# A change to a kernel

A Trainium2 kernel in raw Bass. Each change is traced through the code before it is run; then its result is given, and at the end why.

## The inputs

The reference program's inputs, by name, type and shape:

~~~text
x: float32 [16, 64, 256]
ctx_2048: float32 [16, 64, 256]
mask_BxS2_bk0: bool [16, 64]
g_xattn: float32 [2]
g_ffn: float32 [2]
L0_xattn_w: float32 [256]
L0_xattn_u: float32 [256]
L0_ffn_w_gate_up: float32 [2048, 256]
L0_ffn_w_proj: float32 [256, 1024]
L1_ffn_weight: float32 [256, 256]
L1_ffn_weight_scale: float32 []
L1_ffn_bias: float32 [256]
~~~

## The kernel

This version passes the check below. Parts that the changes do not touch are left out, as marked.

~~~python
from contextlib import ExitStack
import concourse.bass as bass
from concourse import mybir
from concourse.alu_op_type import AluOpType as ALU
ACT = mybir.ActivationFunctionType
AX_X = mybir.AxisListType.X
F32 = mybir.dt.float32
BF16 = mybir.dt.bfloat16
FP16 = mybir.dt.float16
U16 = mybir.dt.uint16
U32 = mybir.dt.uint32
U8 = mybir.dt.uint8
P = 128
LN_EPS = 1e-5
RMS_EPS = 2.0 ** -23
GROUP = 64
SCALE_MIN = 1e-8
WARM_UP = 10
WARM_LAST = 6
WARM_TURN = 8
BONUS_CAP = 60.0
FP8_MAX = 448.0
# ... lines 23 to 25 left out
MASKED = 1e30
def gated_blocks(nc, x, ctx_in, mask, g_xattn, g_ffn, w_decay, u_bonus, w_gate_up, w_proj,
                 w_lin, w_lin_scale, b_lin, out):
    B, T, C = x.shape
    H = w_proj.shape[1]
    NTOK = B * T
    TILES = NTOK // P
    CHUNKS = 2
    TPC = TILES // CHUNKS
    CT = TPC * P
    BPC = B // CHUNKS
    CH = C // P
    HT = H // P
    RG = 4
    PAIRS = 6
    UNITS = 2 * TILES
    PARTS = [(0, 2), (2, 2), (4, 2), (6, 1), (7, 1)]
    LOW_DVE = 8
    TANH_FROM = 11
    SPACE = [6, 7, 4, 5, 0]
    LAST = [(0, 2), (2, 2), (4, 2), (6, 1), (7, 1)]
    LAST_BANK = [1, 2, 3, 6, 5]
    X_PARTS = [(0, 2), (2, 2), (4, 2), (6, 2)]
    XN_BANKS = [(2, 3), (6, 7)]
    GU_PAIRS = 4
    QUANT_ORDER = [0, 1, 4, 2, 3, 5]
    SCALE_ROWS = 24
    SCALE_ROW = [0, 8, 4, 12, 16, 20]
    BLOCKS = SCALE_ROWS // 2
    WARM_FRONT = 6
    WARM_ROWS = 16
    GUARD_ROWS = 65
    X_PIECES = [(0, 2), (2, 4), (4, 8)]
    WQ_GATE, WQ_UP, WQ_PROJ = [1, 4], [2, 5], [3, 6]
    assert (C, T, H, CT) == (256, 64, 1024, 512)
    with ExitStack() as ctx:
        def sb(name, shape, dt=F32):
            return ctx.enter_context(nc.sbuf_tensor(name, shape, dt))
        def sem(name):
            return ctx.enter_context(nc.semaphore(name))
        ps = ctx.enter_context(nc.psum_tensor("ps", [P, 8, 512], F32))
        xs = sb("xs", [P, TILES, C])
# ... lines 68 to 74 left out
        wabs = sb("wabs", [P, PAIRS, 1024], BF16)
        wscale = sb("wscale", [P, PAIRS, 1024], BF16)
        wmask = sb("wmask", [P, 2, 1024], BF16)
        wsign = sb("wsign", [P, 2, 1024], BF16)
        ident = sb("ident", [P, P])
        sign_bits = sb("sign_bits", [P, 1], U32)
        group_sum = sb("group_sum", [P, BLOCKS, SCALE_ROWS], BF16)
        group_spread = sb("group_spread", [SCALE_ROWS, BLOCKS, P], BF16)
        neg_bf = sb("neg_bf", [P, P], BF16)
        scales = sb("scales", [SCALE_ROWS, 512], BF16)
        scale_max = sb("scale_max", [16, 1])
        wu_row = sb("wu_row", [2, C])
        gate_row = sb("gate_row", [1, 5])
        dec_ones = sb("dec_ones", [P, BPC * (T + 1)])
        minus_half = sb("minus_half", [P, TPC])
        t_row = sb("t_row", [GUARD_ROWS, CT], BF16)
        ngrow = sb("ngrow", [1, C])
        ngres = sb("ngres", [1, C])
        ngres2 = sb("ngres2", [1, C], BF16)
# ... lines 94 to 99 left out
        tg = sb("tg", [P, 4])
# ... lines 101 to 105 left out
        stats = sb("stats", [P, TILES, 6])
        mv = sb("mv", [P, 4, TILES, 2])
# ... lines 108 to 137 left out
        E = sb("E", [P, TILES, P])
# ... lines 139 to 156 left out
        ET = wp_raw[:, 0, :]
# ... lines 158 to 162 left out
        res = xs
        in_x = [sem("in_x0"), sem("in_x1"), sem("in_x2")]
# ... lines 165 to 175 left out
        rest_ready = sem("rest_ready")
# ... lines 177 to 181 left out
        ident_ready = sem("ident_ready")
        const_ready = sem("const_ready")
        group_0 = sem("group_0")
        spread_0 = sem("spread_0")
        group_ready = sem("group_ready")
        edges_ready = sem("edges_ready")
        dec_0 = sem("dec_0")
        dec_ready = sem("dec_ready")
        cols_ready = sem("cols_ready")
        decay_exp = sem("decay_exp")
        tg_ready = sem("tg_ready")
        guard_rows = sem("guard_rows")
        GV_ready = sem("GV_ready")
        vT_ready = sem("vT_ready")
        kT_ready = sem("kT_ready")
        ctxT_ready = sem("ctxT_ready")
        G_ready = sem("G_ready")
        den_ready = sem("den_ready")
        ln_den = sem("ln_den")
        inv_ready = sem("inv_ready")
        scan_ready = sem("scan_ready")
# ... lines 203 to 207 left out
        y_ready = sem("y_ready")
        yT_ready = sem("yT_ready")
        res_ready = [sem(f"res_ready{i}") for i in range(4)]
        mv_ready = [sem(f"mv_ready{i}") for i in range(4)]
        ve_ready = sem("ve_ready")
        rstd_ready = [sem(f"rstd_ready{i}") for i in range(4)]
        xn_ready = [sem(f"xn_ready{i}") for i in range(4)]
        xn_ready_act = sem("xn_ready_act")
        own_v = sem("own_v")
# ... lines 217 to 262 left out
        wl_f = sem("wl_f")
# ... lines 264 to 282 left out
        ROW_GROUPS = [0, 2, 1, 3]
        def unit(n):
            if n < 2 * TPC:
                return n % TPC, n // TPC
            return n // 2, n % 2
        def proj_at(i):
            bank = (4, 4, 5, 5, 4, 4, 5, 0)[i]
            o = 0 if i >= 6 else (i % 2) * C
            return ps[:, bank, o:o + C]
        def xn_bank(k):
            return ps[:, XN_BANKS[k // 2][k % 2], :].rearrange("p (c t) -> p c t", c=CH)
        def part_tile(q, j):
            o = (j % 2) * C
            return ps[:, SPACE[q], o:o + C]
        def by_half(a):
            return a.rearrange("p (c t) -> p c t", c=CH)
        def last_tokens(k):
            first, n = LAST[k]
            return slice(first * P, (first + n) * P)
        def xqt_block(k):
            return xqt[:, :, last_tokens(k)]
        def xqa_block(k):
            return xqa[:, :, last_tokens(k)]
        def xq_block(k):
            return xq[:, :, last_tokens(k)]
# ... lines 308 to 329 left out
        def _(pool):
            own = [0]
            def link(ins):
                own[0] += 1
                ins.then_inc(own_p, 1)
                pool.wait_ge(own_p, own[0])
# ... lines 336 to 351 left out
            def power_and_shift(stage, first, n, count):
                tiles = slice(first, first + n)
                pool.wait_ge(mv_ready[stage], count)
                link(pool.tensor_scalar(ve[:, stage, tiles], mv[:, stage, tiles, 1], LN_EPS, 1.0, ALU.add, ALU.mult))
                pool.tensor_tensor(rstd[:, stage, tiles], ve[:, stage, tiles], minus_half[:, 0:n],
                                   ALU.pow).then_inc(rstd_ready[stage], 1)
                link(pool.tensor_scalar(nmean[:, tiles], mv[:, stage, tiles, 0], -1.0, 0.0, ALU.mult, ALU.add))
                pool.wait_ge(rstd_ready[stage], count)
                pool.tensor_tensor(shift[:, tiles], nmean[:, tiles], rstd[:, stage, tiles],
                                   ALU.mult).then_inc(shift_ready, 1)
            def power(stage, first, n, count):
                tiles = slice(first, first + n)
                pool.wait_ge(mv_ready[stage], count)
                link(pool.tensor_scalar(ve[:, stage, tiles], mv[:, stage, tiles, 1], LN_EPS, 1.0, ALU.add, ALU.mult))
                pool.tensor_tensor(rstd[:, stage, tiles], ve[:, stage, tiles], minus_half[:, 0:n],
                                   ALU.pow).then_inc(rstd_ready[stage], 1)
# ... lines 368 to 370 left out
            pool.wait_ge(tg_ready, 2)
            pool.tensor_tensor(wls_tg[:, :], wls[:, :], tg[:, 3:4], ALU.mult).then_inc(wls_ready, 1)
            def weight_part(n):
                if n == 0:
                    pool.wait_ge(wl_f, 1)
                    ins = pool.tensor_scalar(wl_parts[:, 0, :, :], wl[:, :, :], 1.0, 0.0, ALU.mult, ALU.add)
                elif n == 1:
                    ins = pool.tensor_tensor(wl_res[:, 0, :, :], wl[:, :, :], wl_parts[:, 0, :, :], ALU.subtract)
                elif n == 2:
                    ins = pool.tensor_scalar(wl_parts[:, 1, :, :], wl_res[:, 0, :, :], 1.0, 0.0, ALU.mult, ALU.add)
                else:
                    ins = pool.tensor_tensor(wl_parts[:, 2, :, :], wl_res[:, 0, :, :], wl_parts[:, 1, :, :], ALU.subtract)
                ins.then_inc(wl_ready, 1)
            def mean_square(q):
                first, n = PARTS[q]
                tiles = slice(first, first + n)
                pool.wait_ge(sq_ready, 2 * (first + n) + (2 if q == 0 else 0))
                link(pool.tensor_tensor(msum[:, tiles], ssq[:, 0, tiles], ssq[:, 1, tiles], ALU.add))
                link(pool.tensor_scalar(msq[:, tiles], msum[:, tiles], 1.0 / H, rms_eps[:, 0:1], ALU.mult, ALU.add))
                link(pool.tensor_tensor(rinv[:, tiles], msq[:, tiles], minus_half[:, 0:n], ALU.pow))
                pool.tensor_scalar(rcoef[:, tiles], rinv[:, tiles], tg[:, 2:3], 0.0, ALU.mult,
                                   ALU.add).then_inc(rms_ready, 1)
# ... lines 393 to 399 left out
            pool.wait_ge(in_bias, 16)
            pool.tensor_scalar(bias_g[:, :], bias_bc[:, :], tg[:, 3:4], 0.0, ALU.mult, ALU.add).then_inc(bias_ready, 1)
            for n in range(4):
                if n > 0:
# ... lines 404 to 416 left out
        def _(act):
            act.dma_start(wu_row[0:1, :], w_decay.rearrange("(a c) -> a c", a=1)).then_inc(in_wu, 16)
            act.dma_start(wu_row[1:2, :], u_bonus.rearrange("(a c) -> a c", a=1)).then_inc(in_wu, 16)
            act.dma_start(gate_row[:, 0:2], g_xattn.rearrange("(a c) -> a c", a=1)).then_inc(in_gates, 16)
            act.dma_start(gate_row[:, 2:4], g_ffn.rearrange("(a c) -> a c", a=1)).then_inc(in_gates, 16)
            act.dma_start(gate_row[:, 4:5], w_lin_scale.rearrange("(a c) -> a c", a=1)).then_inc(in_gates, 16)
            act.preload_act_table_set("exp_and_others")
            act.wait_ge(gates_ps, 1)
            act.activation(tg[:, :], ps[:, 6, 0:4], ACT.Tanh).then_inc(tg_ready, 1)
            act.activation(wls[:, :], ps[:, 6, 4:5], ACT.Copy, scale=-1.0).then_inc(tg_ready, 1)
            act.preload_act_table_set("natural_log_exp_and_others")
            act.wait_ge(cols_ready, 2)
            act.activation(exp_out[:, :], exp_in[:, :], ACT.Exp).then_inc(decay_exp, 1)
            act.wait_ge(dec_0, 2)
            act.wait_ge(decay_exp, 1)
            for c in range(CH):
                act.activation(dec[:, c, :], dec_ones[:, :], ACT.Copy, scale=decay[:, c:c + 1]).then_inc(dec_ready, 1)
            def front_values(h):
                for c in range(CH):
                    act.wait_ge(vT_ready, CH * h + c + 1)
                    act.activation(ctxT[:, c, h * CT:(h + 1) * CT], ps[:, 2 + c, :], ACT.Copy).then_inc(ctxT_ready, 1)
            def front_keys(h):
                if h == 0:
                    act.wait_ge(edges_ready, 1)
                for c in range(CH):
                    k = CH * h + c
                    kps = ps[:, c, :].rearrange("p (b t) -> p b t", t=T)
                    act.wait_ge(kT_ready, k + 1)
                    act.activation(kv[:, k, 0, :, 1:T + 1], kps, ACT.Exp).then_inc(G_ready, 1)
            def invert(k):
                act.wait_ge(den_ready, k + 1)
                act.activation(den[:, k, :], den[:, k, :], ACT.Ln).then_inc(ln_den, 1)
                act.wait_ge(ln_den, k + 1)
                act.activation(den[:, k, :], den[:, k, :], ACT.Exp, scale=-1.0).then_inc(inv_ready, 1)
            def ln_apply(stage, first, n, count):
                act.wait_ge(shift_ready, count)
                for i in range(first, first + n):
                    ins = act.activation(xn[:, i, :], res[:, i, :], ACT.Identity, scale=rstd[:, stage, i:i + 1],
                                         bias=shift[:, i:i + 1])
                ins.then_inc(xn_ready_act, 1)
            def weights_in(p):
                act.wait_ge(wT_ps, p + 1)
                act.activation(wT[:, p, :], ps[:, 4 + 2 * (p % 2):6 + 2 * (p % 2), :].rearrange("p a b -> p (a b)"), ACT.Copy).then_inc(wT_ready, 1)
            def rest_in(n):
                p = QUANT_ORDER[n]
                act.wait_ge(rest_ps, n + 1)
                act.activation(wscale[:, p, :].rearrange("p (a b) -> p a b", a=2), ps[:, 6:8, :],
                               ACT.Copy).then_inc(rest_ready, 1)
            def xn_high(k):
                h, o = X_PARTS[k][0] // TPC, (X_PARTS[k][0] % TPC) * P
                act.wait_ge(xnT_ps, k + 1)
                act.activation(xhi[:, h, :, o:o + 2 * P], xn_bank(k), ACT.Copy).then_inc(xhi_ready, 1)
            def xn_low(k):
                h, o = X_PARTS[k][0] // TPC, (X_PARTS[k][0] % TPC) * P
                act.wait_ge(xleft_ps, k + 1)
                act.activation(xlo[:, h, :, o:o + 2 * P], xn_bank(k), ACT.Copy).then_inc(xlo_ready, 1)
            front_values(0)
            front_keys(0)
            weights_in(0)
            weights_in(1)
            front_values(1)
            weights_in(2)
            weights_in(3)
            invert(0)
            front_keys(1)
            weights_in(4)
            weights_in(5)
            invert(1)
            rest_in(0)
            rest_in(1)
            invert(2)
            ln_apply(1, 0, TPC // 2, 1)
            xn_high(0)
            xn_high(1)
            xn_low(0)
            xn_low(1)
            invert(3)
            act.preload_act_table_set("silu_and_others")
            def silu(n):
                act.wait_ge(gate_ps, n + 1)
                if n >= 2:
                    act.wait_ge(h_ready, n - 1)
                if n < TANH_FROM:
                    act.activation(sil[:, n % 2, :], ps[:, 0, :], ACT.Silu).then_inc(sil_ready, 1)
                else:
                    act.activation(sil[:, n % 2, :], ps[:, 0, :], ACT.Tanh, scale=0.5).then_inc(th_ready, 1)
            def square(n):
                i, f = unit(n)
                act.wait_ge(h_ready, n + 1)
                act.activation(sq[:, n % 2, :], hbuf[:, n % 2, :], ACT.Square, accum_out=ssq[:, f, i:i + 1]).then_inc(sq_ready, 1)
            def h_high(n):
                act.wait_ge(hT_ps, n + 1)
                act.activation(hhi[:, n % 2, :], ps[:, 3, :], ACT.Copy).then_inc(hhi_ready, 1)
            def h_low(n):
                act.wait_ge(left_ps, n + 1)
                act.activation(hlo[:, n % 2, :], ps[:, 3, :], ACT.Copy).then_inc(hlo_ready, 1)
            def linear_weight():
                act.wait_ge(wlT_ps, 1)
                act.wait_ge(wls_ready, 1)
                act.activation(wl[:, :, :].rearrange("p c o -> p (c o)"), ps[:, 7, :], ACT.Copy,
                               scale=wls_tg[:, 0:1]).then_inc(wl_f, 1)
            def channels_in(out, q, ps_sem, done):
                first, n = PARTS[q]
                act.wait_ge(ps_sem, q + 1)
                act.activation(out[:, :, first * P:(first + n) * P],
                               ps[:, SPACE[q], 0:CH * n * P].rearrange("p (c t) -> p c t", c=CH), ACT.Copy).then_inc(done, 1)
            def softmax_exp(q):
                first, n = PARTS[q]
                act.wait_ge(scs_ready, q + 1)
                act.wait_ge(E_0, 1)
                for s in range(2):
                    r = slice(64 * s, 64 * s + 64)
                    act.activation(E[r, first:first + n, 64 * s:64 * s + 64], scs[r, first:first + n, :],
                                   ACT.Exp).then_inc(E_ready, 1)
            def attn_in(q):
                first, n = PARTS[q]
                act.wait_ge(ET_ps, q + 1)
                act.activation(ET[:, first * P:(first + n) * P], ps[:, SPACE[q], 0:n * P], ACT.Copy).then_inc(ET_ready, 1)
            for n in range(UNITS):
                if n == TANH_FROM:
# ... lines 537 to 590 left out
            def magnitude(k, scale):
                act.activation(xqa_block(k), xn3T[:, :, last_tokens(k)], ACT.Abs, scale=scale[:, 0:1]).then_inc(xqa_ready, 1)
            def scaled(k):
                act.activation(xqt_block(k), xn3T[:, :, last_tokens(k)], ACT.Copy, scale=finv[:, 0:1]).then_inc(xqv_ready, 1)
# ... lines 595 to 604 left out
        def _(pe):
            def front_values(h):
                pe.wait_ge(in_ctx[h], 16)
                for c in range(CH):
                    if h > 0:
                        pe.wait_ge(ctxT_ready, CH * (h - 1) + c + 1)
                    for i in range(TPC):
                        t = pe.transpose(ps[:, 2 + c, i * P:(i + 1) * P],
                                         ctx_sb[:, h * TPC + i, c * P:(c + 1) * P], ident[:, :])
                    t.then_inc(vT_ready, 1)
            def front_keys(h):
# ... lines 616 to 619 left out
                for c in range(CH):
# ... lines 621 to 625 left out
                    mm = pe.matmul(ps[:, c, :], ngparts[0:GUARD_ROWS, c * P:(c + 1) * P], t_row[0:GUARD_ROWS, :],
                                   start=False, stop=True, skip_group_check=True)
                    mm.then_inc(kT_ready, 1)
            def weight_transposes(p):
                if p < GU_PAIRS:
# ... lines 631 to 646 left out
            def weight_sums(p):
                if p == 0:
                    pe.wait_ge(wT_ready, PAIRS)
                    pe.wait_ge(group_ready, 2)
                pe.wait_ge(wabs_ready, p + 1)
                for a in range(2):
                    mm = pe.matmul(ps[0:SCALE_ROWS, 6, :], group_sum[:, SCALE_ROW[p] // 2 + a, :],
                                   wabs[:, p, a * 512:(a + 1) * 512], start=(p == 0 and a == 0),
                                   stop=(p == PAIRS - 1 and a == 1), skip_group_check=True)
                mm.then_inc(wsum_ps, 1)
            def weight_rest(n):
                p = QUANT_ORDER[n]
                if n == 0:
                    pe.wait_ge(wT_ready, PAIRS)
                    pe.wait_ge(spread_ready, 1)
                    pe.wait_ge(neg_ready, 2)
                else:
                    pe.wait_ge(rest_ready, n)
                pe.wait_ge(wsc_ready, 1)
                pe.wait_ge(wabs_ready, p + 1)
                for a in range(2):
                    bank = 6 + a
                    pe.matmul(ps[:, bank, :], group_spread[:, SCALE_ROW[p] // 2 + a, :], scales[:, :],
                              start=True, stop=False)
                    mm = pe.matmul(ps[:, bank, :], neg_bf[:, :], wabs[:, p, a * 512:(a + 1) * 512], start=False, stop=True)
                mm.then_inc(rest_ps, 1)
            def spread_scales():
                pe.wait_ge(scale_max_ready, 1)
                t = pe.transpose(ps[:, 4, 0:16], scale_max[:, :].broadcast_to([16, P]), ident[0:16, 0:16])
                t.then_inc(gspread_ps, 1)
            def spread_greatest():
                pe.wait_ge(xn3T_ready, 2)
                pe.wait_ge(amax_ready, 1)
                pe.transpose(ps[:, 7, 0:P], amax1[:, :].broadcast_to([P, P]), ident[:, :]).then_inc(aspread_ps, 1)
            def y_back(h):
                pe.wait_ge(y_ready, CH * (h + 1))
                if h == 0:
                    pe.wait_ge(ctxT_ready, CHUNKS * CH)
                else:
                    pe.wait_ge(rest_ready, PAIRS)
                    pe.wait_ge(wl_f, 1)
                for i in range(TPC):
                    for c in range(CH):
                        o = (i % 2) * C + c * P
                        t = pe.transpose(ps[:, XN_BANKS[h][i // 2], o:o + P], y[:, CH * h + c, i * P:(i + 1) * P], ident[:, :])
                    if i % 2:
                        t.then_inc(yT_ready, 1)
            def ffn_in(k):
                first, n = X_PARTS[k]
                bank = XN_BANKS[k // 2][k % 2]
                pe.wait_ge(res_ready[1], (1, 1, 2, 3)[k])
                if k == 0:
                    pe.wait_ge(xn_ready_act, 1)
                else:
                    pe.wait_ge(xn_ready[1], k)
                for c in range(CH):
                    for i in range(n):
                        o = (c * n + i) * P
                        t = pe.matmul(ps[:, bank, o:o + P], xn[:, first + i, c * P:(c + 1) * P], ident[:, :],
                                      start=(c == 0 and i == 0), stop=False, is_transpose=True, skip_group_check=True)
                t.then_inc(xnT_ps, 1)
            def ffn_in_left(k):
                first, n = X_PARTS[k]
                h, o = first // TPC, (first % TPC) * P
                pe.wait_ge(xhi_ready, k + 1)
                pe.matmul(xn_bank(k), neg_ident[:, :], xhi[:, h, :, o:o + n * P], start=False, stop=True,
                          skip_group_check=True).then_inc(xleft_ps, 1)
            def channel_major(stage, q, ready):
                first, n = PARTS[q]
                if stage == 2:
                    pe.wait_ge(xn_ready[2], q + 1)
                    if q < 2:
                        pe.wait_ge(xlo_ready, q + 3)
                elif q < 2:
                    pe.wait_ge(xn_ready_act, q + 2)
                else:
                    pe.wait_ge(xn_ready[3], q - 1)
                for c in range(CH):
                    for i in range(n):
                        o = (c * n + i) * P
                        t = pe.transpose(ps[:, SPACE[q], o:o + P], xn[:, first + i, c * P:(c + 1) * P], ident[:, :])
                t.then_inc(ready, 1)
            def products(n, up):
                i, f = unit(n)
                h, o = i // TPC, (i % TPC) * P
                bank = 1 + n % 2 if up else 0
                for c in range(CH):
                    w = wT[:, 2 * f + up, c * 512:(c + 1) * 512]
                    pe.matmul(ps[:, bank, :], xhi[:, h, c, o:o + P], w, start=(c == 0), stop=False)
                    mm = pe.matmul(ps[:, bank, :], xlo[:, h, c, o:o + P], w, start=False, stop=(c == CH - 1))
                return mm
            def gate(n):
                if n == 0:
                    pe.wait_ge(G_ready, CHUNKS * CH)
                    pe.wait_ge(xlo_ready, 2)
                    pe.wait_ge(wq_ready, WQ_GATE[0])
                if n == TPC:
                    pe.wait_ge(wq_ready, WQ_GATE[1])
                if n == 2 * TPC:
                    pe.wait_ge(xlo_ready, 3)
                if n == 3 * TPC:
                    pe.wait_ge(xlo_ready, 4)
                if n >= 1:
                    pe.wait_ge(sil_ready, n)
                products(n, 0).then_inc(gate_ps, 1)
            def up(n):
                if n == 0:
                    pe.wait_ge(wq_ready, WQ_UP[0])
                if n == TPC:
                    pe.wait_ge(wq_ready, WQ_UP[1])
                if n >= 2:
                    pe.wait_ge(h_ready, n - 1)
                products(n, 1).then_inc(up_ps, 1)
            def h_back(n):
                pe.wait_ge(h_ready, n + 1)
                if n >= 1:
                    pe.wait_ge(hlo_ready, n)
                for j in range(4):
                    t = pe.matmul(ps[:, 3, j * P:(j + 1) * P], hbuf[:, n % 2, j * P:(j + 1) * P], ident[:, :],
                                  start=(j == 0), stop=False, is_transpose=True, skip_group_check=True)
                t.then_inc(hT_ps, 1)
            def h_left(n):
                pe.wait_ge(hhi_ready, n + 1)
                pe.matmul(ps[:, 3, :], neg_ident[:, :], hhi[:, n % 2, :], start=False, stop=True,
                          skip_group_check=True).then_inc(left_ps, 1)
            def project(n):
                i, f = unit(n)
                if n == 0:
                    pe.wait_ge(gmax_done, 1)
                    pe.wait_ge(wT_ready, PAIRS)
                    pe.wait_ge(wq_ready, WQ_PROJ[0])
                if n == TPC:
                    pe.wait_ge(wq_ready, WQ_PROJ[1])
                if n == 8:
                    pe.wait_ge(res_ready[2], 1)
                if n == 12:
                    pe.wait_ge(res_ready[2], 2)
                if n == 14:
                    pe.wait_ge(sil_ready, UNITS)
# ... lines 786 to 792 left out
                if f == 1:
                    mm.then_inc(proj_ps, 1)
            def scores(q):
                first, n = PARTS[q]
                pe.wait_ge(qT_ready, q + 1)
                for i in range(n):
                    for s in range(2):
                        r = (first + i) * P + 64 * s
                        for c in range(CH):
                            mm = pe.matmul(ps[64 * s:64 * s + 64, SPACE[q], i * T:(i + 1) * T],
                                           qT[:, c, r:r + 64], ctxT[:, c, r:r + 64],
                                           start=(c == 0), stop=(c == CH - 1))
                mm.then_inc(sc_ps, 1)
            def probs_back(q):
                first, n = PARTS[q]
                pe.wait_ge(E_ready, 2 * (q + 1))
                pe.wait_ge(sc_read, q + 1)
                for i in range(n):
                    t = pe.transpose(ps[:, SPACE[q], i * P:(i + 1) * P], E[:, first + i, :], ident[:, :])
                t.then_inc(ET_ps, 1)
            def attend(q):
                first, n = PARTS[q]
                pe.wait_ge(ET_ready, q + 1)
                for i in range(n):
                    mm = pe.matmul(part_tile(q, i), ET[:, (first + i) * P:(first + i + 1) * P],
                                   ctx_sb[:, first + i, :], start=True, stop=True)
                mm.then_inc(att_ps, 1)
            def linear_weight():
                pe.wait_ge(in_wlin, 16)
                pe.wait_ge(rest_ready, PAIRS)
                for c in range(CH):
                    for o in range(2):
                        t = pe.transpose(ps[:, 7, c * C + o * P:c * C + (o + 1) * P],
                                         wlin_raw[:, o, c * P:(c + 1) * P], ident[:, :])
                t.then_inc(wlT_ps, 1)
            def residual_back(k):
                first, n = LAST[k]
                pe.wait_ge(res_ready[3], k + 1)
                if k == 0:
                    pe.wait_ge(bias_ready, 1)
# ... lines 833 to 842 left out
                for i in range(n):
                    pe.matmul(ps[:, LAST_BANK[k], i * C:(i + 1) * C], ident[:, :], res[:, first + i, :], start=False,
                              stop=False, skip_group_check=True)
            def keep_warm(n, bank, data):
                if bank == 7:
                    pe.wait_ge(xn3T_ready, 2)
                if bank == 4:
                    pe.wait_ge(xn3T_ready, 3)
                for _ in range(n):
                    pe.matmul(ps[:, bank, :], neg_bf[:, :], data[:, 0, 0:512], start=True, stop=True)
            pe.wait_ge(ident_ready, 1)
            for _ in range(WARM_ROWS):
                pe.transpose(ps[:, 7, 0:P], ident[:, :], ident[:, :])
# ... lines 856 to 867 left out
            pe.wait_ge(cols_ready, 2)
            pe.wait_ge(tg_ready, 2)
            weight_transposes(0)
            weight_transposes(1)
            front_values(1)
            weight_transposes(2)
            weight_transposes(3)
            front_keys(1)
            weight_transposes(4)
            weight_transposes(5)
            pe.wait_ge(neg_ready, 2)
            pe.wait_ge(wabs_ready, 1)
            pe.wait_ge(G_ready, CHUNKS * CH)
            keep_warm(WARM_FRONT, 0, wabs)
            for p in range(PAIRS):
                weight_sums(p)
            y_back(0)
            weight_rest(0)
            weight_rest(1)
            spread_scales()
            ffn_in(0)
            ffn_in(1)
            ffn_in_left(0)
            ffn_in_left(1)
            weight_rest(2)
            for n in range(UNITS + 2):
# ... lines 894 to 972 left out
        def _(dve):
            own = [0]
            def step(ins):
                own[0] += 1
                ins.then_inc(own_v, 1)
                return own[0]
            def after(count):
                dve.wait_ge(own_v, count)
            def ln_stats(stage, first, n):
                last = None
                for i in range(first, first + n):
                    if stage == 0 and (i, i + 2) in X_PIECES:
                        dve.wait_ge(in_x[i // 2], 16)
                    now = step(dve.bn_stats(stats[:, i, :], res[:, i, :]))
                    if i > first:
                        after(last)
                        step(dve.bn_aggr(mv[:, stage, i - 1, :], stats[:, i - 1, :]))
                    last = now
                after(last)
                dve.bn_aggr(mv[:, stage, first + n - 1, :], stats[:, first + n - 1, :]).then_inc(mv_ready[stage], 1)
            def ln_apply(stage, first, n, count):
                dve.wait_ge(mv_ready[stage], count)
                dve.wait_ge(rstd_ready[stage], count)
                for i in range(first, first + n):
                    ins = dve.tensor_scalar(xn[:, i, :], res[:, i, :], mv[:, stage, i, 0:1], rstd[:, stage, i:i + 1],
                                            ALU.subtract, ALU.mult)
                ins.then_inc(xn_ready[stage], 1)
            def wkv_product(k):
                h, c = k // CH, k % CH
                v = ctxT[:, c, h * CT:(h + 1) * CT].rearrange("p (b t) -> p b t", t=T)
                dve.wait_ge(ctxT_ready, k + 1)
                dve.wait_ge(G_ready, k + 1)
                dve.tensor_tensor(kv[:, k, 1, :, 1:T + 1], kv[:, k, 0, :, 1:T + 1], v, ALU.mult).then_inc(GV_ready, 1)
            def wkv_scan(k):
                c = k % CH
                if k < CH:
                    dve.wait_ge(dec_ready, c + 1)
                dve.wait_ge(GV_ready, k + 1)
                for w in range(2):
                    scan = dve.tensor_tensor_scan(sums[:, k, w, :, :].rearrange("p b t -> p (b t)"), dec[:, c, :],
                                                  kv[:, k, w, :, :].rearrange("p b t -> p (b t)"), 0.0, ALU.mult, ALU.add)
                scan.then_inc(scan_ready, 1)
            def wkv_bonus(k):
                c = k % CH
                dve.wait_ge(scan_ready, k + 1)
                for w in range(2):
                    ins = dve.scalar_tensor_tensor(out=ratio[:, w, k, :].rearrange("p (b t) -> p b t", t=T),
                                                   in0=kv[:, k, w, :, 1:T + 1], scalar=gain[:, c:c + 1],
                                                   in1=sums[:, k, w, :, 0:T], op0=ALU.mult, op1=ALU.add)
                    ins.then_inc(den_ready if w == 0 else Rv_ready, 1)
            def den_scan(k):
                dve.wait_ge(G_ready, k + 1)
                dve.tensor_tensor_scan(sums[:, k, 0, :, :].rearrange("p b t -> p (b t)"), dec[:, k % CH, :],
                                       kv[:, k, 0, :, :].rearrange("p b t -> p (b t)"), 0.0, ALU.mult,
                                       ALU.add).then_inc(den_scanned, 1)
            def den_bonus(k):
                c = k % CH
                dve.wait_ge(den_scanned, k - CH + 1)
                dve.scalar_tensor_tensor(out=den[:, k, :].rearrange("p (b t) -> p b t", t=T),
                                         in0=kv[:, k, 0, :, 1:T + 1], scalar=gain[:, c:c + 1],
                                         in1=sums[:, k, 0, :, 0:T], op0=ALU.mult, op1=ALU.add).then_inc(den_ready, 1)
            def num_scan(k):
                dve.wait_ge(GV_ready, k + 1)
                dve.tensor_tensor_scan(sums[:, k, 1, :, :].rearrange("p b t -> p (b t)"), dec[:, k % CH, :],
                                       kv[:, k, 1, :, :].rearrange("p b t -> p (b t)"), 0.0, ALU.mult,
                                       ALU.add).then_inc(scan_ready, 1)
            def num_bonus(k):
                c = k % CH
                dve.wait_ge(scan_ready, k + 1)
                dve.scalar_tensor_tensor(out=y[:, k, :].rearrange("p (b t) -> p b t", t=T),
                                         in0=kv[:, k, 1, :, 1:T + 1], scalar=gain[:, c:c + 1],
                                         in1=sums[:, k, 1, :, 0:T], op0=ALU.mult, op1=ALU.add).then_inc(Rv_ready, 1)
            def wkv(k):
                wkv_product(k)
                wkv_scan(k)
                wkv_bonus(k)
            def wkv_out(k):
                dve.wait_ge(Rv_ready, k + 1)
                dve.wait_ge(inv_ready, k + 1)
                dve.tensor_tensor(y[:, k, :], y[:, k, :], den[:, k, :], ALU.mult).then_inc(y_ready, 1)
            def residual(stage, first, n, src, coef, count):
                for i in range(n):
                    ins = dve.scalar_tensor_tensor(out=res[:, first + i, :], in0=src(i),
                                                   scalar=coef(first + i), in1=res[:, first + i, :],
                                                   op0=ALU.mult, op1=ALU.add)
                ins.then_inc(res_ready[stage], 1)
                dve.wait_ge(res_ready[stage], count)
            def mix_out():
                dve.wait_ge(tg_ready, 1)
                dve.wait_ge(yT_ready, 2)
                residual(1, 0, TPC, lambda i: ps[:, XN_BANKS[0][i // 2], (i % 2) * C:(i % 2 + 1) * C], lambda i: tg[:, 0:1], 1)
            def mix_pair(k):
                dve.wait_ge(yT_ready, k + 1)
                residual(1, 2 * k, 2, lambda i: ps[:, XN_BANKS[1][k - 2], i * C:(i + 1) * C], lambda i: tg[:, 0:1], k)
            def weights_abs(p):
                dve.wait_ge(wT_ready, p + 1)
                dve.tensor_scalar(wabs[:, p, :].bitcast(U16), wT[:, p, :].bitcast(U16), 0x7FFF, None,
                                  ALU.bitwise_and).then_inc(wabs_ready, 1)
            def weights_scale():
                dve.wait_ge(wsum_ps, PAIRS)
                dve.tensor_scalar(scales[:, :], ps[0:SCALE_ROWS, 6, :], 1.0 / GROUP, SCALE_MIN,
                                  ALU.mult, ALU.max).then_inc(wsc_ready, 1)
            def greatest_scales():
                dve.wait_ge(wsc_ready, 1)
                dve.tensor_reduce(scale_max[:, :], scales[0:16, :], AX_X, ALU.max).then_inc(scale_max_ready, 1)
            def quant_sign(p):
                n = QUANT_ORDER.index(p)
                b = n % 2
                dve.wait_ge(wmag_ready, n + 1)
                dve.scalar_tensor_tensor(out=wT[:, p, :].bitcast(U32), in0=wT[:, p, :].bitcast(U32), scalar=sign_bits[:, 0:1],
                                         in1=wmask[:, b, :].bitcast(U32), op0=ALU.bitwise_and,
                                         op1=ALU.bitwise_or).then_inc(wq_ready, 1)
            def quant_here_0(p):
                n = QUANT_ORDER.index(p)
                b = n % 2
                dve.wait_ge(rest_ready, n + 1)
                if n >= 2:
                    dve.wait_ge(wq_ready, n - 1)
                dve.tensor_tensor(wsign[:, b, :], wscale[:, p, :], wabs[:, p, :], ALU.is_lt).then_inc(own_mask, 1)
                dve.tensor_tensor(wmask[:, b, :], wabs[:, p, :], wscale[:, p, :], ALU.add).then_inc(own_mask, 1)
            def quant_here_1(p):
                n = QUANT_ORDER.index(p)
                b = n % 2
                dve.wait_ge(own_mask, 2 * n + 2)
                dve.tensor_tensor(wmask[:, b, :], wmask[:, b, :], wsign[:, b, :], ALU.mult).then_inc(wmag_ready, 1)
            def quant_here(p):
                quant_here_0(p)
                quant_here_1(p)
            def gate_product(n):
                b = n % 2
                dve.wait_ge(th_ready, n - TANH_FROM + 1)
                dve.scalar_tensor_tensor(out=sil[:, b, :], in0=sil[:, b, :], scalar=1.0, in1=ps[:, 0, :],
                                         op0=ALU.add, op1=ALU.mult).then_inc(sil_ready, 1)
            def h_low(n):
                dve.wait_ge(hhi_ready, n + 1)
                dve.tensor_tensor(hlo[:, n % 2, :], ps[:, 3, :], hhi[:, n % 2, :], ALU.subtract).then_inc(hlo_ready, 1)
# ... lines 1109 to 1121 left out
            def ffn_out(q):
                first, n = PARTS[q]
                dve.wait_ge(rms_ready, q + 1)
                dve.wait_ge(proj_ps, first + n)
                residual(2, first, n, lambda i: proj_at(first + i), lambda i: rcoef[:, i:i + 1], q + 1)
# ... lines 1127 to 1140 left out
            def masks():
                dve.wait_ge(in_mask, 32)
                dve.tensor_scalar(mask_f[:, :, :], mask_u8[:, :, :], 1.0, 0.0, ALU.mult, ALU.add).then_inc(mask_f_ready, 1)
                dve.memset(E[:, :, :], 0.0).then_inc(E_0, 1)
                dve.wait_ge(mask_f_ready, 1)
                dve.tensor_scalar(mask_add[:, :, :], mask_f[:, :, :], -1.0, MASKED, ALU.add, ALU.mult).then_inc(mask_ready, 1)
            def softmax_out(q):
                first, n = PARTS[q]
                tiles = slice(first, first + n)
                dve.wait_ge(E_ready, 2 * (q + 1))
                after(step(dve.tensor_reduce(ssum[:, tiles], E[:, tiles, :], AX_X, ALU.add)))
                after(step(dve.reciprocal(sinv[:, tiles], ssum[:, tiles])))
                after(step(dve.scalar_tensor_tensor(out=scoef[:, tiles], in0=sinv[:, tiles], scalar=tg[:, 1:2],
                                                    in1=valid[:, tiles], op0=ALU.mult, op1=ALU.mult)))
            def attn_out(q):
                first, n = PARTS[q]
                dve.wait_ge(att_ps, q + 1)
                residual(3, first, n, lambda j: part_tile(q, j), lambda i: scoef[:, i:i + 1], q + 1)
            def part_stats(stage, q):
                ln_stats(stage, *PARTS[q])
            def part_apply(stage, q):
                ln_apply(stage, *PARTS[q], q + 1)
            def greatest(q):
                first, n = PARTS[q]
                if q < 2:
                    dve.wait_ge(xn_ready_act, q + 2)
                else:
                    dve.wait_ge(xn_ready[3], q - 1)
                return step(dve.tensor_reduce(amax[:, q:q + 1], xn[:, first:first + n, :].rearrange("p i c -> p (i c)"),
                                              AX_X, ALU.max, apply_absolute_value=True))
            dve.memset(sign_bits[:, :], 0x80008000)
            dve.memset(ngparts[:, :], 0.0).then_inc(guard_rows, 1)
            dve.memset(group_sum[:, :, :], 0.0).then_inc(group_0, 1)
            dve.wait_ge(group_0, 1)
            diagonal = group_sum.rearrange("p k m -> p (k m)")
            for s in range(2):
                dve.memset(diagonal[64 * s:64 * s + 64, s:s + (BLOCKS - 1) * (SCALE_ROWS + 2) + 1:SCALE_ROWS + 2],
                           1.0).then_inc(group_ready, 1)
            dve.wait_ge(ident_ready, 1)
            dve.tensor_scalar(neg_ident[:, :], ident[:, :], -1.0, None, ALU.mult).then_inc(neg_ready, 1)
            dve.tensor_scalar(neg_bf[:, :], ident[:, :], -1.0, None, ALU.mult).then_inc(neg_ready, 1)
            def power_of_two():
                dve.wait_ge(gspread_ps, 1)
                dve.tensor_reduce(gmax_all[:, :], ps[:, 4, 0:16].rearrange("p (g n) -> p g n", g=2), AX_X,
                                  ALU.max).then_inc(gmax_done, 1)
                dve.wait_ge(gmax_done, 1)
                after(step(dve.tensor_tensor(prod[:, :], gmax_all[:, 0:1], gmax_all[:, 1:2], ALU.mult)))
                after(step(dve.tensor_scalar(pexp[:, :].bitcast(mybir.dt.uint32), prod[:, :].bitcast(mybir.dt.uint32),
                                             0x7F800000, None, ALU.bitwise_and)))
                after(step(dve.reciprocal(prod[:, :], pexp[:, :])))
                after(step(dve.tensor_scalar(pscale[:, :], prod[:, :], 0.25, None, ALU.mult)))
                dve.tensor_scalar(rms_eps[:, :], pscale[:, :], pscale[:, 0:1], RMS_EPS, ALU.mult, ALU.mult)
# ... lines 1193 to 1197 left out
            n1 = step(dve.tensor_scalar(guard[:, :], wcol, 0.0, None, ALU.max))
            dve.tensor_scalar(exp_in[:, 0:CH], wcol, 0.0, None, ALU.min).then_inc(cols_ready, 1)
            dve.tensor_scalar(ngrow[:, :], wu_row[0:1, :], -1.0, 0.0, ALU.mult, ALU.min).then_inc(guard_rows, 1)
            after(n1)
# ... lines 1202 to 1214 left out
            ln_apply(0, 0, TPC, 1)
            dve.wait_ge(in_x[2], 16)
            ln_stats(0, TPC, TPC)
            wkv(0)
            ln_apply(0, TPC, TPC, 2)
            weights_abs(0)
            wkv(1)
            weights_abs(1)
            wkv_out(0)
            for p in range(2, PAIRS):
                weights_abs(p)
            wkv_out(1)
            den_scan(2)
            weights_scale()
            mix_out()
            ln_stats(1, 0, TPC)
            den_bonus(2)
            greatest_scales()
            ln_apply(1, TPC // 2, TPC // 2, 1)
            den_scan(3)
            den_bonus(3)
            quant_here(0)
            quant_sign(0)
            quant_here(1)
            quant_sign(1)
            power_of_two()
            for n in range(UNITS):
                ffn_mul(n)
# ... lines 1243 to 1276 left out
                if n == 8:
                    part_apply(2, 0)
                    masks()
                    dve.tensor_reduce(valid[:, :], mask_f[:, :, :], AX_X, ALU.max)
                    dve.tensor_scalar(pscale_half[:, :], pscale[:, :], 0.5, None, ALU.mult).then_inc(halved, 1)
                if n == 9:
                    ffn_out(1)
# ... lines 1284 to 1352 left out
_INS = ['x', 'ctx_2048', 'mask_BxS2_bk0', 'g_xattn', 'g_ffn', 'L0_xattn_w', 'L0_xattn_u', 'L0_ffn_w_gate_up',
        'L0_ffn_w_proj', 'L1_ffn_weight', 'L1_ffn_weight_scale', 'L1_ffn_bias']
_OUTS = [((16, 64, 256), 'float32')]
def kernel(**inputs):
# ... lines 1357 to 1362 left out
    for name in _INS:
# ... lines 1364 to 1367 left out
        args.append(nc.dram_tensor(f"in_{name}_dram", a.shape, _mybir.dt.from_np(a.dtype), kind="ExternalInput").ap())
    for i, (shape, dtype) in enumerate(_OUTS):
        dt = _mybir.dt.from_np(_np.dtype(dtype))
        args.append(nc.dram_tensor(f"out_{i}_dram", shape, dt, kind="ExternalOutput").ap())
# ... lines 1372 to 1376 left out
~~~

## The check

Each version is built for the chip and then run in the instruction-level simulator with its race detector on. The run must end, and the outputs must be finite and agree with the reference within bounds. A version can fail by a data race, a semaphore race, a deadlock, NaN or inf, wrong values, a read of memory that it has not written, or a refusal by the build. The simulator fills memory that was never written with NaN and refuses most reads of bytes that still belong to an earlier tile. The race detector takes semaphore waits and drains, with what follows from them, as order. Queue order serves between TensorE's matmuls and transposes, except in the row-tile case below; on another engine it does not order a compute instruction's write after an earlier compute instruction's read, whatever the distance. It also counts as data races, when nothing orders them, two engines on one PSUM bank and 32-partition quadrant, reads included; two matmuls from different row tiles of one tiling mode into one bank and quadrant; and two Pool instructions in which different Q7 cores both read or both write the same 16 partitions, the cores being counted from each operand's start partition. A wait on an engine's compute instruction covers its earlier compute instructions. Most reads of SBUF or PSUM bytes last written under another tensor's name are refused, padding included.

## Change 1, to the kernel above

~~~diff
--- before.py
+++ after.py
@@ -81,6 +81,7 @@
         group_sum = sb("group_sum", [P, BLOCKS, SCALE_ROWS], BF16)
         group_spread = sb("group_spread", [SCALE_ROWS, BLOCKS, P], BF16)
         neg_bf = sb("neg_bf", [P, P], BF16)
+        ident_tg = sb("ident_tg", [P, P])
         scales = sb("scales", [SCALE_ROWS, 512], BF16)
         scale_max = sb("scale_max", [16, 1])
         wu_row = sb("wu_row", [2, C])
@@ -190,6 +191,9 @@
         cols_ready = sem("cols_ready")
         decay_exp = sem("decay_exp")
         tg_ready = sem("tg_ready")
+        ident_tg_ready = sem("ident_tg_ready")
+        mix_ps = sem("mix_ps")
+        mix_ready = sem("mix_ready")
         guard_rows = sem("guard_rows")
         GV_ready = sem("GV_ready")
         vT_ready = sem("vT_ready")
@@ -425,6 +429,9 @@
             act.activation(tg[:, :], ps[:, 6, 0:4], ACT.Tanh).then_inc(tg_ready, 1)
             act.activation(wls[:, :], ps[:, 6, 4:5], ACT.Copy, scale=-1.0).then_inc(tg_ready, 1)
             act.preload_act_table_set("natural_log_exp_and_others")
+            act.wait_ge(ident_ready, 1)
+            act.wait_ge(tg_ready, 1)
+            act.activation(ident_tg[:, :], ident[:, :], ACT.Copy, scale=tg[:, 0:1]).then_inc(ident_tg_ready, 1)
             act.wait_ge(cols_ready, 2)
             act.activation(exp_out[:, :], exp_in[:, :], ACT.Exp).then_inc(decay_exp, 1)
             act.wait_ge(dec_0, 2)
@@ -462,6 +469,9 @@
                 act.wait_ge(rest_ps, n + 1)
                 act.activation(wscale[:, p, :].rearrange("p (a b) -> p a b", a=2), ps[:, 6:8, :],
                                ACT.Copy).then_inc(rest_ready, 1)
+            def mix_in(b):
+                act.wait_ge(mix_ps, b + 1)
+                act.activation(res[:, 2 * b:2 * b + 2, :].rearrange("p i c -> p (i c)"), ps[:, b, :], ACT.Copy).then_inc(mix_ready, 1)
             def xn_high(k):
                 h, o = X_PARTS[k][0] // TPC, (X_PARTS[k][0] % TPC) * P
                 act.wait_ge(xnT_ps, k + 1)
@@ -482,14 +492,18 @@
             weights_in(4)
             weights_in(5)
             invert(1)
+            mix_in(0)
+            mix_in(1)
             rest_in(0)
             rest_in(1)
-            invert(2)
-            ln_apply(1, 0, TPC // 2, 1)
+            act.wait_ge(mix_ready, 2)
+            ln_apply(1, 0, 2, 1)
+            ln_apply(1, 2, 2, 1)
             xn_high(0)
             xn_high(1)
             xn_low(0)
             xn_low(1)
+            invert(2)
             invert(3)
             act.preload_act_table_set("silu_and_others")
             def silu(n):
@@ -680,25 +694,41 @@
                 pe.transpose(ps[:, 7, 0:P], amax1[:, :].broadcast_to([P, P]), ident[:, :]).then_inc(aspread_ps, 1)
             def y_back(h):
                 pe.wait_ge(y_ready, CH * (h + 1))
-                if h == 0:
-                    pe.wait_ge(ctxT_ready, CHUNKS * CH)
-                else:
-                    pe.wait_ge(rest_ready, PAIRS)
-                    pe.wait_ge(wl_f, 1)
+                pe.wait_ge(rest_ready, PAIRS)
+                pe.wait_ge(wl_f, 1)
                 for i in range(TPC):
                     for c in range(CH):
                         o = (i % 2) * C + c * P
                         t = pe.transpose(ps[:, XN_BANKS[h][i // 2], o:o + P], y[:, CH * h + c, i * P:(i + 1) * P], ident[:, :])
                     if i % 2:
                         t.then_inc(yT_ready, 1)
+            def mix_x():
+                pe.wait_ge(in_x[0], 16)
+                pe.wait_ge(in_x[1], 16)
+                pe.wait_ge(G_ready, CHUNKS * CH)
+                for i in range(TPC):
+                    o = (i % 2) * C
+                    pe.matmul(ps[:, i // 2, o:o + C], ident[:, :], xs[:, i, :], start=(i % 2 == 0), stop=False,
+                              skip_group_check=True)
+            def mix_y():
+                pe.wait_ge(y_ready, CH)
+                pe.wait_ge(ident_tg_ready, 1)
+                for i in range(TPC):
+                    for c in range(CH):
+                        o = (i % 2) * C + c * P
+                        mm = pe.matmul(ps[:, i // 2, o:o + P], y[:, c, i * P:(i + 1) * P], ident_tg[:, :], start=False,
+                                       stop=(i % 2 == 1 and c == CH - 1), skip_group_check=True)
+                    if i % 2:
+                        mm.then_inc(mix_ps, 1)
             def ffn_in(k):
                 first, n = X_PARTS[k]
                 bank = XN_BANKS[k // 2][k % 2]
-                pe.wait_ge(res_ready[1], (1, 1, 2, 3)[k])
-                if k == 0:
-                    pe.wait_ge(xn_ready_act, 1)
+                if k < 2:
+                    pe.wait_ge(ctxT_ready, CHUNKS * CH)
+                    pe.wait_ge(xn_ready_act, k + 1)
                 else:
-                    pe.wait_ge(xn_ready[1], k)
+                    pe.wait_ge(res_ready[1], k - 1)
+                    pe.wait_ge(xn_ready[1], k - 1)
                 for c in range(CH):
                     for i in range(n):
                         o = (c * n + i) * P
@@ -718,7 +748,7 @@
                     if q < 2:
                         pe.wait_ge(xlo_ready, q + 3)
                 elif q < 2:
-                    pe.wait_ge(xn_ready_act, q + 2)
+                    pe.wait_ge(xn_ready_act, q + 3)
                 else:
                     pe.wait_ge(xn_ready[3], q - 1)
                 for c in range(CH):
@@ -737,7 +767,8 @@
                 return mm
             def gate(n):
                 if n == 0:
-                    pe.wait_ge(G_ready, CHUNKS * CH)
+                    pe.wait_ge(mix_ready, 2)
+                    pe.wait_ge(mv_ready[1], 1)
                     pe.wait_ge(xlo_ready, 2)
                     pe.wait_ge(wq_ready, WQ_GATE[0])
                 if n == TPC:
@@ -878,10 +909,10 @@
             pe.wait_ge(neg_ready, 2)
             pe.wait_ge(wabs_ready, 1)
             pe.wait_ge(G_ready, CHUNKS * CH)
-            keep_warm(WARM_FRONT, 0, wabs)
+            mix_x()
             for p in range(PAIRS):
                 weight_sums(p)
-            y_back(0)
+            mix_y()
             weight_rest(0)
             weight_rest(1)
             spread_scales()
@@ -1057,13 +1088,21 @@
                                                    op0=ALU.mult, op1=ALU.add)
                 ins.then_inc(res_ready[stage], 1)
                 dve.wait_ge(res_ready[stage], count)
-            def mix_out():
-                dve.wait_ge(tg_ready, 1)
-                dve.wait_ge(yT_ready, 2)
-                residual(1, 0, TPC, lambda i: ps[:, XN_BANKS[0][i // 2], (i % 2) * C:(i % 2 + 1) * C], lambda i: tg[:, 0:1], 1)
+            def mix_stats():
+                last = None
+                for i in range(TPC):
+                    if i % 2 == 0:
+                        dve.wait_ge(mix_ready, i // 2 + 1)
+                    now = step(dve.bn_stats(stats[:, i, :], res[:, i, :]))
+                    if i > 0:
+                        after(last)
+                        step(dve.bn_aggr(mv[:, 1, i - 1, :], stats[:, i - 1, :]))
+                    last = now
+                after(last)
+                dve.bn_aggr(mv[:, 1, TPC - 1, :], stats[:, TPC - 1, :]).then_inc(mv_ready[1], 1)
             def mix_pair(k):
-                dve.wait_ge(yT_ready, k + 1)
-                residual(1, 2 * k, 2, lambda i: ps[:, XN_BANKS[1][k - 2], i * C:(i + 1) * C], lambda i: tg[:, 0:1], k)
+                dve.wait_ge(yT_ready, k - 1)
+                residual(1, 2 * k, 2, lambda i: ps[:, XN_BANKS[1][k - 2], i * C:(i + 1) * C], lambda i: tg[:, 0:1], k - 1)
             def weights_abs(p):
                 dve.wait_ge(wT_ready, p + 1)
                 dve.tensor_scalar(wabs[:, p, :].bitcast(U16), wT[:, p, :].bitcast(U16), 0x7FFF, None,
@@ -1163,7 +1202,7 @@
             def greatest(q):
                 first, n = PARTS[q]
                 if q < 2:
-                    dve.wait_ge(xn_ready_act, q + 2)
+                    dve.wait_ge(xn_ready_act, q + 3)
                 else:
                     dve.wait_ge(xn_ready[3], q - 1)
                 return step(dve.tensor_reduce(amax[:, q:q + 1], xn[:, first:first + n, :].rearrange("p i c -> p (i c)"),
@@ -1226,11 +1265,9 @@
             wkv_out(1)
             den_scan(2)
             weights_scale()
-            mix_out()
-            ln_stats(1, 0, TPC)
+            mix_stats()
             den_bonus(2)
             greatest_scales()
-            ln_apply(1, TPC // 2, TPC // 2, 1)
             den_scan(3)
             den_bonus(3)
             quant_here(0)
~~~

### Trace

1. Hunks in order.
 - `ident_tg` [P,P] fp32 is added (512 bytes per partition), with semaphores `ident_tg_ready`, `mix_ps`, `mix_ready`.
 - ACT writes `ident_tg` after the second table preload. `mix_in(b)` copies PSUM bank b into `res` tiles 2b and 2b+1.
 - ACT's list becomes `mix_in` 0 and 1, `rest_in` 0 and 1, a wait on `mix_ready`, two stage-1 `ln_apply` calls, xn high/low, then `invert(2)` and `invert(3)`.
 - `y_back` keeps only the h=1 waits. `mix_x` and `mix_y` use banks 0 and 1. `ffn_in` waits change.
 - `channel_major` and `greatest` wait for `q + 3`. `gate(0)` waits on `mix_ready` and `mv_ready[1]`.
 - PE drops the warm-up and `y_back(0)` for `mix_x` and `mix_y`. DVE drops `mix_out` and its stage-1 `ln_apply`, gains `mix_stats`, and renumbers `mix_pair`.

2. `ident_tg`: does its scale exist? ACT waits `ident_ready` 1 and `tg_ready` 1. Both `tg_ready` increments come from ACT, Tanh first, and the Trainium skill states that ScalarE's queue is strict FIFO, so the first count is the Tanh. The full [128,128] is written and PE waits `ident_tg_ready` 1 before reading. Copy with a [P,1] scale is a legal form, as `dec` uses it.

3. `mix_x`: are banks 0 and 1 free? Their last printed users are the `front_keys` matmuls, read by ACT's `Exp` with `G_ready`. PE waits `G_ready` 4, so all four reads are done. The operand `xs` tiles 0 to 3 come from pieces (0,2) and (2,4), and `in_x[0]` and `in_x[1]` are both awaited.

4. Accumulation in these banks. Trip i=0 has start on bank 0, columns 0–255. Trip i=1 has no start on columns 256–511. The Trainium skill's PSUM page says a starting matmul clears the written-bits of the whole 2 KiB bank on the quadrants written, so i=1 overwrites. Trips i=2 and 3 repeat this in bank 1. `weight_sums` lies between in bank 6, so it clears nothing here. `mix_y` adds with start False everywhere, on set bits.

5. Values of `mix_y`: `y[:, c, tokens]` is stationary (channels by tokens), and the moving operand is the identity scaled by tg0. The output is tokens by channels, y.T times tg0, at column `(i%2)*C + c*P`. With x already there, the result is x + tg0·y, which is what the removed `residual(1, 0, TPC, ...)` computed. Both operands are fp32. `y_ready` 2 covers `wkv_out(0)` and `wkv_out(1)`.

6. `mix_in`: `mix_ps` reaches 1 after i=1 and 2 after i=3, so ACT reads bank 0 while PE may write only bank 1. It overwrites `res`, which is `xs`. Earlier readers are DVE's stage-0 `bn_stats` and `ln_apply`, and PE's `mix_x`. The DVE reads precede `wkv_out(1)`, whose increment PE awaited; PE's reads precede `mix_ps`. Both are ordered before the write.

7. Next writer of banks 0 and 1: `gate(0)` has `mix_ready` 2, and its wait stands ahead of the products in bank 0. `up(0)` uses bank 1; the loop's order is in left-out lines. `up(0)` also consumes `xlo`, and the printed protection sits in `gate(0)`, as did the waits it relied on earlier.

8. Banks 2 and 3: with `y_back(0)` gone, is `ffn_in(0)` unguarded? It now has `ctxT_ready` 4, covering ACT's copies of `front_values`. `ffn_in(1)` writes bank 3 under the same wait.

9. `mix_stats`: at i=0 it waits `mix_ready` 1, at i=2 `mix_ready` 2. Each `bn_aggr` follows `after(last)`; the final one increments `mv_ready[1]` to 1. Rewriting `stats[0..3]` follows stage-0 aggregates; DVE's own `ln_apply(0, ...)` waited `mv_ready[0]`. Later stage-2 statistics come after a wait on a higher `mv_ready[1]` in the stage-1 apply of the second half, which covers this aggregate.

10. ACT's `ln_apply(1, 2, 2, 1)` reads `shift` and `rstd` of tiles 2 and 3. Is `shift` formed there? The Pool call is left out, but the old DVE `ln_apply(1, TPC // 2, TPC // 2, 1)` used `rstd` of those tiles at count 1, and old ACT awaited the first `shift_ready`. `power_and_shift` computes both over one range, so one call over four tiles fits. ACT's own write-read on `res` is held by `act.wait_ge(mix_ready, 2)`.

11. Old contents of `xn[0:4]`: PE read them in the front. ACT passed `kT_ready` 4 in `front_keys(1)` first, so the overwrite is ordered. PE then needs `xn_ready_act` 1 and 2 for `ffn_in` 0 and 1. Later stage-3 applies make 3 and 4, matching `q + 3` for q=0 and 1 in both users.

12. Counts of the second half. `yT_ready` now gains only 1 and 2; `mix_pair(2)` waits 1, `mix_pair(3)` waits 2. Each increments `res_ready[1]` to 1 and 2, matching counts `k - 1`. `ffn_in(2)` and `(3)` wait `res_ready[1]` 1, 2 and `xn_ready[1]` 1, 2, the DVE increment for tiles 2 and 3 having gone.

13. The removed `dve.wait_ge(tg_ready, 1)`: who orders `tg` for `mix_pair` and `softmax_out`? `mix_stats` waits on `mix_ready`, incremented by ACT after the Tanh. That closes it.

14. Deadlock? ACT's `invert(1)` precedes `mix_in(0)`. PE's `weight_sums` precedes `mix_y`, so DVE's `weights_scale` passes before `mix_stats`. `rest_in(0)` needs `weight_rest(0)`, which needs `wsc_ready`, already given. `ffn_in(0)` needs `spread_scales`, hence `greatest_scales`, which follows `den_bonus(2)`; neither needs `invert(2)`. DVE reaches `den_bonus(3)` without ACT's late inverts. The chain runs forward.

15. Later writes to `res[0:4]` by `ffn_out`: `gate(0)` awaits `mv_ready[1]`, so the statistics reads are finished before `proj_ps`, which `ffn_out` awaits. ACT's apply reads precede `xn_ready_act`, which PE awaited too.

16. Every changed count agrees with its producers. The riskiest access is `mix_in`'s overwrite of `xs`, closed by `pe.wait_ge(y_ready, CH)` ahead of `mix_ps`. Remaining doubt lies in left-out callers and the Pool call. The forecast is a pass.

Verdict before the run: it passes the check (chance of passing: 85 in 100).

### Result

The version passed the check. It also gave the right result on a Trainium2 chip.

## Why change 1 passed

A near version failed with a data race:

~~~text
PsumBankConflict: PSUM bank conflict (core 0): Activation READ(ps) and the earlier DVE READ(ps) both use PSUM bank 0, partitions 0-31, and nothing orders them: the earlier instruction is DVE instruction #63 and engine Activation is only synchronized with DVE instructions through #59.
Prior Instruction I-1563 : DVE BNStats out=[dt.float32@stats_set+6:[[48, 128], [1, 6]]] in=[dt.float32@ps_set+256:[[4096, 128], [1, 256]]]  update:S[own_v]++1
Current Instruction I-278 : ACT Activation wait:S[mix_ps]>=1 out=[dt.float32@xs_set:[[2048, 128], [1, 512]]] in=[dt.float32@ps_set:[[4096, 128], [1, 512]], 0, 1, 0] func=ActivationFunctionType.Copy  update:S[mix_ready]++1
~~~

From that version to this one:

~~~diff
--- before.py
+++ after.py
@@ -1093,7 +1093,6 @@
                 for i in range(TPC):
                     if i % 2 == 0:
-                        dve.wait_ge(mix_ps, i // 2 + 1)
-                    o = (i % 2) * C
-                    now = step(dve.bn_stats(stats[:, i, :], ps[:, i // 2, o:o + C]))
+                        dve.wait_ge(mix_ready, i // 2 + 1)
+                    now = step(dve.bn_stats(stats[:, i, :], res[:, i, :]))
                     if i > 0:
                         after(last)
~~~

The place most likely to break is PSUM bank 0 when `mix_ps` reaches 1. `mix_in(0)` on ACT then reads the whole bank. In the near version DVE was released by the same count: `dve.wait_ge(mix_ps, i // 2 + 1)` followed by `bn_stats` on `ps[:, i // 2, o:o + C]`. Both engines waited on PE and neither waited on the other. The message names exactly that pair: DVE #63, BNStats of `ps_set+256` (tile 1), and the Activation reading 512 columns with `wait:S[mix_ps]>=1`. Two reads conflict. The deciding rule stands in the message and the check, and the Trainium skill's PSUM page gives it too, saying that ScalarE-read with VectorE-read on one bank and quadrant raises `PSUM_COLLISION`.

In the passing version `dve.wait_ge(mix_ready, i // 2 + 1)` and `dve.bn_stats(stats[:, i, :], res[:, i, :])` make ACT the only reader of banks 0 and 1 here, and order DVE after ACT's write of `res`. PE's reuse of bank 0 is held by `pe.wait_ge(mix_ready, 2)` in `gate(0)`. The chip gave the right result for this version. The near version is not run on a chip.

The trace in hindsight. The forecast was right. Step 9 came nearest, with "at i=0 it waits `mix_ready` 1, at i=2 `mix_ready` 2", but no step asked whether ACT and DVE could read bank 0 together. Step 15 does count the statistics as reads of `res`, without drawing from it that DVE stays out of bank 0. One false phrase: step 6, "PE may write only bank 1"; once `mix_ps` is 1, PE may also go on to `weight_rest(0)`, which writes banks 6 and 7 with no wait on `mix_ready`. That is harmless to bank 0. Left-out lines carried step 7 (loop order), step 9 (the second-half stage-1 apply), step 10 (the Pool call) and part of step 11 (`front_keys`). The pass settles those doubts for the checker, and the chip result shows no harm in the one result given.

To carry over. When a change has one engine evacuate a PSUM bank that another engine also consumes, check that the two reads are ordered or that the second consumer takes the SBUF copy after the evacuation's semaphore; a shared wait on the producing matmul orders neither read against the other.
